# Reworked staging buffers, store and load order, taps load, and gate-bias preparation in a conv + residual + GRU kernel

A Trainium2 kernel in raw Bass, reviewed for correctness before it was run.

## The reference

~~~python
import numpy as np
import jax
import jax.numpy as jnp
def _softmax(x, axis=-1):
    return jax.nn.softmax(x, axis=axis)
def _gelu(x):
    return jax.nn.gelu(x, approximate=True)
def _silu(x):
    return jax.nn.silu(x)
def _sigmoid(x):
    return jax.nn.sigmoid(x)
def _layernorm(x, axis=-1, eps=1e-05):
    m = jnp.mean(x, axis=axis, keepdims=True)
    v = jnp.var(x, axis=axis, keepdims=True)
    return (x - m) / jnp.sqrt(v + eps)
def _scatter_add(tgt, idx, src, axis=0):
    return tgt.at[idx].add(src)
def _segment_sum(src, seg, n):
    return jax.ops.segment_sum(src, seg, n)
kernel_name = 'mk_cond_resid_d2_seqx_r4_56b5e0'
def setup_inputs(seed: int=0):
    np.random.seed(seed)
    _w = jnp.asarray
    def _rec_inputs():
        import jax
        import jax.numpy as jnp
        _rk = jax.random.key(seed)
        x = -0.000125 + 0.9999 * jax.random.normal(jax.random.fold_in(_rk, 1), (128, 64, 512), jnp.float32)
        _lenS = 64 - jax.random.randint(jax.random.fold_in(_rk, 7), (128,), 0, max(1, 64 // 4) + 1, jnp.int32)
        _lenS2 = 64 - jax.random.randint(jax.random.fold_in(_rk, 8), (128,), 0, max(1, 64 // 4) + 1, jnp.int32)
        cond_2048 = 0.000782532 + 0.100527 * jax.random.normal(jax.random.fold_in(_rk, 11), (128, 512), jnp.float32)
        return (x, cond_2048)
    x, cond_2048 = _rec_inputs()
    def _L0_cond_setup():
        import jax, jax.numpy as jnp
        import numpy as np
        key = jax.random.key(seed)
        k1, k2, k3 = jax.random.split(key, 3)
        B, L, D, K = (4, 1024, 512, 4)
        x = jax.random.normal(k1, (B, L, D), dtype=jnp.float32)
        w = jax.random.normal(k2, (K, 1, D), dtype=jnp.float32) * 0.1
        b = jax.random.normal(k3, (D,), dtype=jnp.float32) * 0.1
        return {'x': x, 'w': w, 'b': b}
    _L0_cond_all = _L0_cond_setup()
    _L0_cond_in = {k: v for k, v in _L0_cond_all.items() if k in ('b',)}
    del _L0_cond_all
    def _L1_cond_setup():
        import jax, jax.numpy as jnp
        import numpy as np
        B, T, D = (16, 128, 512)
        key = jax.random.key(seed)
        k0, k1, k2, k3 = jax.random.split(key, 4)
        scale = 1.0 / np.sqrt(D)
        return {'initial_state': jax.random.normal(k0, (B, D), jnp.float32), 'inputs': jax.random.normal(k1, (B, T, D), jnp.float32), 'W_ih': jax.random.normal(k2, (D, 3 * D), jnp.float32) * scale, 'W_hh': jax.random.normal(k3, (D, 3 * D), jnp.float32) * scale, 'b_ih': jnp.zeros((3 * D,), jnp.float32), 'b_hh': jnp.zeros((3 * D,), jnp.float32)}
    _L1_cond_all = _L1_cond_setup()
    _L1_cond_in = {k: v for k, v in _L1_cond_all.items() if k in ('W_ih', 'W_hh', 'b_ih', 'b_hh')}
    del _L1_cond_all
    return {'x': x, 'cond_2048': cond_2048, 'L0_cond_b': _L0_cond_in['b'], 'L1_cond_W_ih': _L1_cond_in['W_ih'], 'L1_cond_W_hh': _L1_cond_in['W_hh'], 'L1_cond_b_ih': _L1_cond_in['b_ih'], 'L1_cond_b_hh': _L1_cond_in['b_hh']}
def reference(x, cond_2048, L0_cond_b, L1_cond_W_ih, L1_cond_W_hh, L1_cond_b_ih, L1_cond_b_hh):
    import jax
    import jax.numpy as jnp
    def _L0_cond_ref(x, w, b):
        import jax, jax.numpy as jnp
        import numpy as np
        K = w.shape[0]
        D = x.shape[-1]
        y = jax.lax.conv_general_dilated(x, w, window_strides=(1,), padding=[(K - 1, 0)], feature_group_count=D, dimension_numbers=('NWC', 'WIO', 'NWC'))
        return y + b
    def _L1_cond_ref(initial_state, inputs, W_ih, W_hh, b_ih, b_hh):
        import jax, jax.numpy as jnp
        import numpy as np
        B, T, D = (16, 128, 512)
        def cell(h, x):
            gi = x @ W_ih + b_ih
            gh = h @ W_hh + b_hh
            i_r, i_z, i_n = jnp.split(gi, 3, axis=-1)
            h_r, h_z, h_n = jnp.split(gh, 3, axis=-1)
            r = jax.nn.sigmoid(i_r + h_r)
            z = jax.nn.sigmoid(i_z + h_z)
            n = jnp.tanh(i_n + r * h_n)
            h_new = (1.0 - z) * n + z * h
            return (h_new, h_new)
        xs = jnp.swapaxes(inputs, 0, 1)
        _, hs = jax.lax.scan(cell, initial_state, xs)
        return jnp.swapaxes(hs, 0, 1)
    x = x + _L0_cond_ref(x, cond_2048[:, None, :], L0_cond_b)
    x = x + _L1_cond_ref(cond_2048, x, L1_cond_W_ih, L1_cond_W_hh, L1_cond_b_ih, L1_cond_b_hh)
    return x
_drawn_inputs = setup_inputs
def setup_inputs(seed=0):
    import zlib
    import numpy as np
    out = dict(_drawn_inputs(seed))
    spreads = {'L1_cond_b_ih': (0.0, 0.1), 'L1_cond_b_hh': (0.0, 0.272)}
    factors = {}
    for name, (base, spread) in spreads.items():
        noise = np.random.default_rng([zlib.crc32(name.encode()), seed]).standard_normal(out[name].shape)
        drawn = base * np.exp(spread * noise) if base else spread * noise
        out[name] = jnp.asarray(drawn.astype(out[name].dtype))
    for name, factor in factors.items():
        out[name] = (out[name] * factor).astype(out[name].dtype)
    return out
~~~

## The kernel before

This version passed the check below.

~~~python
from contextlib import ExitStack
import concourse.bass as bass
from concourse import mybir
P = 128
F32 = mybir.dt.float32
F32R = mybir.dt.float32r
ALU = mybir.AluOpType
ACT = mybir.ActivationFunctionType
KW = 4
RING = 4
SLICE = 32
PIECE = 8
BANK = 512
def conv_residual_gru(
    nc: bass.Bass,
    x: bass.AP,
    taps: bass.AP,
    conv_b: bass.AP,
    w_ih: bass.AP,
    w_hh: bass.AP,
    b_ih: bass.AP,
    b_hh: bass.AP,
    out: bass.AP,
):
    B, T, D = x.shape
    K = taps.shape[0]
    NG = w_ih.shape[1]
    assert B == P and 2 * T == P and NG == 3 * D and D == 4 * P == BANK and K >= T and taps.shape[1] == D
    KB = D // P
    CH = D // (2 * P)
    GROUPS = P // SLICE
    PIECES = SLICE // PIECE
    NPIECE = CH * GROUPS * PIECES
    QUAD = 32
    QUADS = P // QUAD
    BPAIRS = BANK // P
    NBANK = CH * P // BPAIRS
    PBANKS = PIECE // BPAIRS
    STRIPS = P // SLICE
    def x_strip(k, q):
        c, g = k // 2, k % 2 * 2 + q // 2
        return c * 2 * P + q % 2 * P + g * SLICE
    R, Z, N = 0, D, 2 * D
    GROUP_BANKS = NBANK // (CH * GROUPS)
    GCOLS = T * 2 * SLICE
    xres = nc.dram_tensor("xres", [2, KB, B, T, 2 * SLICE], F32, kind="Internal").ap()
    top = [2048]
    def place(name, cols, dtype=F32, parts=P):
        t = nc.alloc_sbuf_tensor_at(name, [parts, cols], dtype, offset=top[0])
        top[0] += cols * KW
        return t
    x0_at = top[0]
    x_sb = [place(f"x_sb{c}", B * P) for c in range(CH)]
    x1_at = x0_at + B * P * KW
    toep1_at = top[0]
    top[0] += T * P * KW
    diag_at = top[0]
    diag = [place(f"diag{n}", PIECE * P) for n in range(2)]
    conv_bias = place("conv_bias", D)
    ident = place("ident", P + T)
    window_at = top[0]
    window = place("window", P + T, F32R)
    in_matrix = place("in_matrix", T)
    taps_at = top[0]
    taps_hi, taps_lo = (place(n, CH * P, F32R) for n in ("taps_hi", "taps_lo"))
    toep0_at = top[0]
    top[0] = toep1_at
    toep_span = place("toep_span", (toep0_at - toep1_at) // KW + T * P)
    to_toep0 = (toep0_at - toep1_at) // KW
    toep = [toep_span[:, to_toep0:to_toep0 + T * P], toep_span[:, 0:T * P]]
    stage_at = top[0]
    stages = [place("stage0", GCOLS)]
    assert top[0] <= nc.SBUF_PARTITION_SIZE_BYTES - 64
    QUARTER = B // 4
    assert QUARTER * P == GCOLS
    top[0] = x1_at + 2 * GCOLS * KW
    stages += [place(f"stage{n}", GCOLS) for n in (1, 2)]
    assert top[0] == toep1_at
    top[0] = x0_at
    kept = place("kept", GROUPS * GCOLS)
    top[0] = x0_at + (GROUPS - 1) * GCOLS * KW
    stages.append(place("stage3", GCOLS))
    STAGE_OF = (1, 2, 0, 3)
    assert top[0] <= x1_at
    top[0] = stage_at
    taps_sb = place("taps_sb", CH * P)
    taps_plus = place("taps_plus", CH * P)
    lag0_row = place("lag0_row", 1)
    top[0] = taps_at
    h = place("h", D)
    assert top[0] <= toep0_at
    top[0] = x0_at
    x_quads = [place(f"x_quads{n}", D) for n in range(RING)]
    xT = place("xT", D)
    assert top[0] <= x0_at + GCOLS * KW
    top[0] = window_at
    x0_stored = place("x0_stored", D // 2)
    assert top[0] <= taps_at
    top[0] = toep0_at
    raw = [place(f"w_{name}_raw", KB * NG) for name in ("ih", "hh")]
    assert top[0] <= stage_at + GCOLS * KW
    top[0] = x1_at
    hi, lo = [], []
    for name in ("ih", "hh"):
        hi.append(place(f"w_{name}_hi", KB * NG, F32R))
        lo.append(place(f"w_{name}_lo", KB * NG, F32R))
    assert top[0] <= diag_at
    top[0] = diag_at
    hT_hi, hT_lo, xT_hi, xT_lo = (place(n, D, F32R) for n in ("hT_hi", "hT_lo", "xT_hi", "xT_lo"))
    x0_kept = place("x0_kept", D // 2)
    assert top[0] <= diag_at + (2 * PIECE * P + D) * KW
    top[0] = toep0_at
    xt = [place(f"xt{n}", D) for n in range(RING)]
    bias_ih, bias_hh = place("bias_ih", NG), place("bias_hh", NG)
    assert top[0] <= toep0_at + KB * NG * KW
    out_t = [place(f"out_t{n}", D) for n in range(RING)]
    pre_r, pre_z, r, z, n_gate = (place(n, D) for n in ("pre_r", "pre_z", "r", "z", "n_gate"))
    new_h, new_x, reset_h, pre_n = (place(n, D) for n in ("new_h", "new_x", "reset_h", "pre_n"))
    h_less_n = place("h_less_n", D)
    assert top[0] <= stage_at + GCOLS * KW
    def stage(g):
        if g >= GROUPS:
            return kept[:, (g - GROUPS) * GCOLS:(g - GROUPS + 1) * GCOLS]
        return stages[STAGE_OF[g]][:, :]
    ctx = ExitStack()
    with ctx:
        bank = [ctx.enter_context(nc.psum_tensor(f"bank{n}", [P, BANK], F32)) for n in range(8)]
        ps_r, ps_z, ps_in, ps_hn, ps_xT, ps_hT = bank[:6]
        def sem(name):
            return ctx.enter_context(nc.semaphore(name))
        taps_loaded = sem("taps_loaded")
        lag0_row_set = sem("lag0_row_set")
        taps_plus_ready = sem("taps_plus_ready")
        taps_hi_ready = sem("taps_hi_ready")
        taps_lo_ready = sem("taps_lo_ready")
        window_ready = sem("window_ready")
        in_matrix_set = sem("in_matrix_set")
        x_loaded = [sem(f"x_loaded{c}") for c in range(CH)]
        shift_done = sem("shift_done")
        toep_even_ready = sem("toep_even_ready")
        toep_odd_ready = sem("toep_odd_ready")
        bias_loaded = sem("bias_loaded")
        diag_zeroed = sem("diag_zeroed")
        ident_set = sem("ident_set")
        diag_ready = sem("diag_ready")
        conv_done = sem("conv_done")
        stage_ready = sem("stage_ready")
        xres_stored = [sem(f"xres_stored{g}") for g in range(CH * GROUPS)]
        early_stored = sem("early_stored")
        raw_loaded = [sem(f"raw_loaded_{name}") for name in ("ih", "hh")]
        w_hi_ready = sem("w_hi_ready")
        w_lo_ready = sem("w_lo_ready")
        h0_loaded = sem("h0_loaded")
        x0_stored_loaded = sem("x0_stored_loaded")
        x0_kept_ready = sem("x0_kept_ready")
        gate_bias_loaded = sem("gate_bias_loaded")
        bias_rz_ready = sem("bias_rz_ready")
        xt_loaded = [sem(f"xt_loaded{n}") for n in range(RING)]
        x_quads_loaded = [sem(f"x_quads_loaded{n}") for n in range(RING)]
        xT0_done = sem("xT0_done")
        xT_ready = sem("xT_ready")
        xT_hi_ready = sem("xT_hi_ready")
        xT_lo_ready = sem("xT_lo_ready")
        hT_done = sem("hT_done")
        hT_hi_ready = sem("hT_hi_ready")
        hT_lo_ready = sem("hT_lo_ready")
        gi_done = sem("gi_done")
        gh_r_done = sem("gh_r_done")
        gh_n_done = sem("gh_n_done")
        gh_z_done = sem("gh_z_done")
        new_x_ready = sem("new_x_ready")
        pre_r_ready = sem("pre_r_ready")
        r_ready = sem("r_ready")
        new_h_ready = sem("new_h_ready")
        reset_h_ready = sem("reset_h_ready")
        pre_n_ready = sem("pre_n_ready")
        n_ready = sem("n_ready")
        h_less_n_ready = sem("h_less_n_ready")
        pre_z_ready = sem("pre_z_ready")
        z_ready = sem("z_ready")
        z_part_ready = sem("z_part_ready")
        h_ready = sem("h_ready")
        out_ready = sem("out_ready")
        out_stored = [sem(f"out_stored{n}") for n in range(RING)]
        ROUNDS = T // RING
        assert T % RING == 0 and ROUNDS >= 3
        def rounds(eng, first, body):
            if first:
                for u in range(RING):
                    body(0, u)
            with eng.Fori(1 if first else 0, ROUNDS - 1) as i:
                for u in range(RING):
                    body(i, u)
            for u in range(RING):
                body(ROUNDS - 1, u)
        def last(i, u):
            return not isinstance(i, bass.RuntimeValue) and i == ROUNDS - 1 and u == RING - 1
        def split_order(which):
            parts = [(k, g) for k in range(KB) for g in (R, Z, N)] if which == 0 else \
                    [(k, g) for g in (R, N, Z) for k in range(KB)]
            return [slice(k * NG + g, k * NG + g + D) for k, g in parts]
        block = ctx.enter_context(nc.Block())
        def to_toeplitz(copy, u):
            first = toep_span[:, u * P:(u + 1) * P]
            both = bass.AP(first.tensor, first.offset, [first.ap[0], [to_toep0, CH], [1, P]])
            return copy(both, bank[u % 8][:, 0:CH * P].rearrange("p (c i) -> p c i", c=CH), in_matrix[:, u:u + 1])
        def load_taps(eng, c):
            for half in range(2):
                ch = (2 * c + half) * P
                eng.dma_start(taps_sb[half * T:(half + 1) * T, (1 - c) * P:(2 - c) * P],
                              taps[K - T:K, ch:ch + P]).then_inc(taps_loaded, 16)
        @block.sync
        def _(sp):
            def load_x(c, b0, b1):
                for half in range(2):
                    ch = (2 * c + half) * P
                    sp.dma_start(
                        x_sb[c][half * T:(half + 1) * T, b0 * P:b1 * P].rearrange("s (b i) -> s b i", i=P),
                        x[b0:b1, :, ch:ch + P].rearrange("b s i -> s b i"),
                    ).then_inc(x_loaded[c], 16)
            def store_group(g):
                sp.wait_ge(stage_ready, (g + 1) * GROUP_BANKS)
                sp.dma_start(xres[g % 2, g // 2].rearrange("b u e -> b (u e)"), stage(g)).then_inc(xres_stored[g], 16)
            load_taps(sp, 0)
            load_x(0, 0, B)
            load_x(1, 0, 2 * QUARTER)
            store_group(0)
            store_group(1)
            sp.wait_ge(xres_stored[0], 16)
            load_x(1, 2 * QUARTER, 3 * QUARTER)
            sp.wait_ge(xres_stored[1], 16)
            load_x(1, 3 * QUARTER, B)
            store_group(2)
            store_group(3)
            def store_times(g, u0, u1, done):
                columns = slice(u0 * 2 * SLICE, u1 * 2 * SLICE)
                sp.dma_start(xres[g % 2, g // 2, :, u0:u1, :].rearrange("b u e -> b (u e)"),
                             stage(g)[:, columns]).then_inc(done, 16)
            store_group(GROUPS)
            sp.wait_ge(diag_ready, NPIECE // CH)
            sp.wait_ge(xres_stored[2], 16)
            for which, w in enumerate((w_ih, w_hh)):
                for k in range(KB):
                    for q in range(STRIPS):
                        row = k * P + q * SLICE if which else x_strip(k, q)
                        sp.dma_start(raw[which][q * SLICE:(q + 1) * SLICE, k * NG:(k + 1) * NG],
                                     w[row:row + SLICE, :]).then_inc(raw_loaded[which], 16)
            def load_xt(u, back):
                for g in range(2):
                    sp.dma_start(
                        xt[u][:, :].rearrange("b (k g e) -> b g k e", k=KB, g=2)[:, g],
                        xres[g, :, :, bass.ds(back, 1), :].rearrange("k b o e -> b k (o e)"),
                    ).then_inc(xt_loaded[u], 16)
            def load_x_quads(u, back):
                for q in range(QUADS):
                    g, e = q // 2, q % 2 * SLICE
                    sp.dma_start(
                        x_quads[u][q * QUAD:(q + 1) * QUAD, :].rearrange("p (w a) -> p w a", a=SLICE),
                        xres[g, :, :, bass.ds(back, 1), e:e + SLICE].rearrange("k (Q p) o a -> p (k Q) (o a)", Q=QUADS),
                    ).then_inc(x_quads_loaded[u], 16)
            sp.dma_start(h[:, :], taps).then_inc(h0_loaded, 16)
            sp.wait_ge(xres_stored[3], 16)
            for g in range(2):
                sp.dma_start(x0_stored[:, :].rearrange("b (k g e) -> b g k e", g=2, e=2 * SLICE)[:, g],
                             xres[g, 0:KB // CH, :, T - 1, :].rearrange("k b e -> b k e")).then_inc(x0_stored_loaded, 16)
            late_groups = range(GROUPS + 1, CH * GROUPS)
            sp.wait_ge(stage_ready, NBANK)
            for g in late_groups:
                store_times(g, T - RING, T, early_stored)
            sp.wait_ge(early_stored, 16 * len(late_groups))
            sp.wait_ge(xres_stored[GROUPS], 16)
            sp.wait_ge(x0_kept_ready, 1)
            load_x_quads(1, T - 2)
            sp.wait_ge(w_lo_ready, KB * 3)
            for b, bias in ((b_ih, bias_ih), (b_hh, bias_hh)):
                sp.dma_start(bias[:, :], b.partition_broadcast(P)).then_inc(gate_bias_loaded, 16)
            load_xt(0, T - 1)
            load_x_quads(2, T - 3)
            load_xt(1, T - 2)
            load_x_quads(3, T - 4)
            for t in (2, 3):
                load_xt(t, T - 1 - t)
            for g in late_groups:
                store_times(g, 0, T - RING, xres_stored[g])
            for g in late_groups:
                sp.wait_ge(xres_stored[g], 16)
            def step(i, u):
                sp.wait_ge(out_ready, i * RING + u + 1)
                t = i * RING + u
                sp.dma_start(out[:, bass.ds(t, 1), :].rearrange("b o d -> b (o d)"),
                             out_t[u][:, :]).then_inc(out_stored[u], 16)
                if isinstance(i, bass.RuntimeValue) or i < ROUNDS - 1:
                    load_xt(u, T - 1 - RING - u - i * RING)
                    load_x_quads(u, T - 1 - RING - u - i * RING)
            rounds(sp, False, step)
            for u in range(RING):
                sp.wait_ge(out_stored[u], 16 * ROUNDS)
        @block.gpsimd
        def _(pool):
            def ones_where(out, base, pattern):
                return nc.gpsimd.affine_select(out=out, in_=out, compare_op=ALU.not_equal, fill=1.0, base=base,
                                               pattern=pattern, channel_multiplier=1)
            nc.gpsimd.memset(lag0_row[:, :], 0.0).then_inc(lag0_row_set, 1)
            for n in range(2):
                pool.wait_ge(lag0_row_set, n + 1)
                ones_where(lag0_row[:, :], 1 - (n + 1) * T, [[0, 1]]).then_inc(lag0_row_set, 1)
            nc.gpsimd.memset(ident[:, :], 0.0).then_inc(ident_set, 1)
            pool.wait_ge(ident_set, 1)
            ones_where(ident[:, :], 0, [[-1, P + T]]).then_inc(ident_set, 1)
            nc.gpsimd.memset(in_matrix[:, :], 1.0).then_inc(in_matrix_set, 1)
            pool.wait_ge(in_matrix_set, 1)
            nc.gpsimd.affine_select(out=in_matrix[0:T, :], in_=in_matrix[0:T, :], compare_op=ALU.is_ge, fill=0.0,
                                    base=T - 1, pattern=[[-1, T]], channel_multiplier=-1).then_inc(in_matrix_set, 1)
            pool.wait_ge(in_matrix_set, 2)
            for n in range(2):
                nc.gpsimd.memset(diag[n][:, :], 0.0).then_inc(diag_zeroed, 1)
        @block.scalar
        def _(act):
            load_taps(act, 1)
            act.dma_start(conv_bias[:, :], conv_b.partition_broadcast(P)).then_inc(bias_loaded, 16)
            act.wait_ge(ident_set, 2)
            nc.scalar.activation(window[:, :], ident[:, :], ACT.Copy).then_inc(window_ready, 1)
            act.wait_ge(taps_plus_ready, 1)
            nc.scalar.activation(taps_hi[:, :], taps_plus[:, :], ACT.Copy).then_inc(taps_hi_ready, 1)
            act.wait_ge(in_matrix_set, 2)
            for u in range(0, T, 2):
                act.wait_ge(shift_done, u + 1)
                to_toeplitz(lambda o, i, m: nc.scalar.activation(o, i, ACT.Identity, scale=m),
                            u).then_inc(toep_even_ready, 1)
            act.wait_ge(diag_zeroed, 2)
            for p in range(NPIECE):
                c, i0 = p // (NPIECE // CH), p % (NPIECE // CH) * PIECE
                if p == 0:
                    act.wait_ge(toep_even_ready, T // 2)
                    act.wait_ge(toep_odd_ready, T // 2)
                if p >= 2:
                    act.wait_ge(conv_done, (p - 1) * PBANKS)
                for half in range(2):
                    rows = slice(half * T, (half + 1) * T)
                    m = nc.scalar.activation(
                        diag[p % 2][rows, :].rearrange("s (i h u) -> s i h u", i=PIECE, h=2)[:, :, half, :],
                        toep[c][rows].rearrange("s (u i) -> s i u", u=T)[:, i0:i0 + PIECE, :], ACT.Copy)
                m.then_inc(diag_ready, 1)
            act.wait_ge(conv_done, NBANK)
            for which in range(2):
                act.wait_ge(raw_loaded[which], 16 * KB * STRIPS)
                for n, cols in enumerate(split_order(which)):
                    nc.scalar.activation(hi[which][:, cols], raw[which][:, cols], ACT.Copy).then_inc(w_hi_ready, 1)
                    if which == 0 and n == 2:
                        act.wait_ge(xT0_done, 1)
                        nc.scalar.activation(xT_hi[:, :], ps_xT[:, :], ACT.Copy).then_inc(xT_hi_ready, 1)
                        act.wait_ge(hT_done, 1)
                        nc.scalar.activation(hT_hi[:, :], ps_hT[:, :], ACT.Copy).then_inc(hT_hi_ready, 1)
            def step(i, u):
                t = i * RING + u
                act.wait_ge(pre_r_ready, t + 1)
                nc.scalar.activation(r[:, :], pre_r[:, :], ACT.Sigmoid).then_inc(r_ready, 1)
                if not last(i, u):
                    act.wait_ge(xT_ready, t + 1)
                    nc.scalar.activation(xT_hi[:, :], xT[:, :], ACT.Copy).then_inc(xT_hi_ready, 1)
                act.wait_ge(pre_n_ready, t + 1)
                nc.scalar.activation(n_gate[:, :], pre_n[:, :], ACT.Tanh).then_inc(n_ready, 1)
                act.wait_ge(pre_z_ready, t + 1)
                nc.scalar.activation(z[:, :], pre_z[:, :], ACT.Sigmoid).then_inc(z_ready, 1)
                if not last(i, u):
                    act.wait_ge(hT_done, t + 2)
                    nc.scalar.activation(hT_hi[:, :], ps_hT[:, :], ACT.Copy).then_inc(hT_hi_ready, 1)
            rounds(act, False, step)
        @block.vector
        def _(dve):
            dve.wait_ge(taps_loaded, 16 * 2 * CH)
            dve.wait_ge(lag0_row_set, 3)
            nc.vector.tensor_scalar(taps_plus[:, :], taps_sb[:, :], lag0_row[:, 0:1], None,
                                    ALU.add).then_inc(taps_plus_ready, 1)
            dve.wait_ge(taps_hi_ready, 1)
            nc.vector.tensor_tensor(taps_lo[:, :], taps_plus[:, :], taps_hi[:, :].bitcast(F32),
                                    ALU.subtract).then_inc(taps_lo_ready, 1)
            dve.wait_ge(in_matrix_set, 2)
            for u in range(1, T, 2):
                dve.wait_ge(shift_done, u + 1)
                to_toeplitz(lambda o, i, m: nc.vector.tensor_scalar(o, i, m, None, ALU.mult),
                            u).then_inc(toep_odd_ready, 1)
            dve.wait_ge(bias_loaded, 16)
            def low_part(lo_out, full, hi_in, hi_ready, lo_ready, count):
                dve.wait_ge(hi_ready, count)
                nc.vector.tensor_tensor(lo_out[:, :], full[:, :], hi_in[:, :].bitcast(F32),
                                        ALU.subtract).then_inc(lo_ready, 1)
            for m in range(NBANK):
                g, i0 = m // GROUP_BANKS, m % GROUP_BANKS * BPAIRS
                c = g // GROUPS
                dve.wait_ge(conv_done, m + 1)
                if i0 == 0 and g == GROUPS - 1:
                    dve.wait_ge(conv_done, (g + 1) * GROUP_BANKS)
                if i0 == 0 and g == CH * GROUPS - 1:
                    dve.wait_ge(xres_stored[GROUPS - 1], 16)
                i1 = (g % GROUPS) * SLICE + i0
                bias = conv_bias[:, c * 2 * P:(c + 1) * 2 * P].rearrange("b (h i) -> b i h", h=2)
                nc.vector.tensor_tensor(
                    stage(g).rearrange("b (u h i) -> b i h u", h=2, i=SLICE)[:, i0:i0 + BPAIRS],
                    bank[m % 8][:, :].rearrange("b (i h u) -> b i h u", i=BPAIRS, h=2),
                    bias[:, i1:i1 + BPAIRS, :].unsqueeze(3).to_broadcast([P, BPAIRS, 2, T]),
                    ALU.add,
                ).then_inc(stage_ready, 1)
            dve.wait_ge(stage_ready, NBANK)
            nc.vector.tensor_copy(
                x0_kept[:, :].rearrange("b (g e) -> b g e", g=GROUPS),
                kept[:, :].rearrange("b (g u e) -> b g u e", g=GROUPS, u=T)[:, :, T - 1, :],
            ).then_inc(x0_kept_ready, 1)
            for which in range(2):
                for n, cols in enumerate(split_order(which)):
                    dve.wait_ge(w_hi_ready, which * KB * 3 + n + 1)
                    nc.vector.tensor_tensor(lo[which][:, cols], raw[which][:, cols], hi[which][:, cols].bitcast(F32),
                                            ALU.subtract).then_inc(w_lo_ready, 1)
                    if which == 0 and n == 2:
                        low_part(xT_lo, ps_xT, xT_hi, xT_hi_ready, xT_lo_ready, 1)
                    if which == 0 and n == 5:
                        low_part(hT_lo, ps_hT, hT_hi, hT_hi_ready, hT_lo_ready, 1)
            dve.wait_ge(gate_bias_loaded, 32)
            nc.vector.tensor_tensor(bias_ih[:, 0:N], bias_ih[:, 0:N], bias_hh[:, 0:N],
                                    ALU.add).then_inc(bias_rz_ready, 1)
            dve.wait_ge(bias_rz_ready, 1)
            def step(i, u):
                t = i * RING + u
                dve.wait_ge(gi_done, t + 1)
                nc.vector.tensor_tensor(new_x[:, :], ps_in[:, :], bias_ih[:, N:NG], ALU.add).then_inc(new_x_ready, 1)
                if not last(i, u):
                    nxt = (u + 1) % RING
                    dve.wait_ge(x_quads_loaded[nxt], 16 * QUADS * (i + 1))
                    dve.wait_ge(xT_lo_ready, t + 1)
                    nc.vector.transpose(xT[:, :], x_quads[nxt][:, :]).then_inc(xT_ready, 1)
                dve.wait_ge(gh_r_done, t + 1)
                nc.vector.tensor_tensor(pre_r[:, :], ps_r[:, :], bias_ih[:, R:R + D], ALU.add).then_inc(pre_r_ready, 1)
                if not last(i, u):
                    low_part(xT_lo, xT, xT_hi, xT_hi_ready, xT_lo_ready, t + 2)
                dve.wait_ge(gh_n_done, t + 1)
                nc.vector.tensor_tensor(new_h[:, :], ps_hn[:, :], bias_hh[:, N:NG], ALU.add).then_inc(new_h_ready, 1)
                dve.wait_ge(new_h_ready, t + 1)
                dve.wait_ge(r_ready, t + 1)
                nc.vector.tensor_tensor(reset_h[:, :], new_h[:, :], r[:, :], ALU.mult).then_inc(reset_h_ready, 1)
                dve.wait_ge(reset_h_ready, t + 1)
                nc.vector.tensor_tensor(pre_n[:, :], reset_h[:, :], new_x[:, :], ALU.add).then_inc(pre_n_ready, 1)
                dve.wait_ge(n_ready, t + 1)
                nc.vector.tensor_tensor(h_less_n[:, :], h[:, :], n_gate[:, :],
                                        ALU.subtract).then_inc(h_less_n_ready, 1)
                dve.wait_ge(gh_z_done, t + 1)
                nc.vector.tensor_tensor(pre_z[:, :], ps_z[:, :], bias_ih[:, Z:Z + D], ALU.add).then_inc(pre_z_ready, 1)
                dve.wait_ge(h_less_n_ready, t + 1)
                dve.wait_ge(z_ready, t + 1)
                nc.vector.tensor_tensor(h_less_n[:, :], z[:, :], h_less_n[:, :], ALU.mult).then_inc(z_part_ready, 1)
                dve.wait_ge(z_part_ready, t + 1)
                nc.vector.tensor_tensor(h[:, :], n_gate[:, :], h_less_n[:, :], ALU.add).then_inc(h_ready, 1)
                dve.wait_ge(h_ready, t + 1)
                dve.wait_ge(xt_loaded[u], 32 * (i + 1))
                if isinstance(i, bass.RuntimeValue) or i > 0:
                    dve.wait_ge(out_stored[u], 16 * i)
                for c in range(CH):
                    m = nc.vector.tensor_tensor(
                        out_t[u][:, c * 2 * P:(c + 1) * 2 * P].rearrange("b (h g i) -> b h g i", h=2, g=GROUPS),
                        xt[u][:, c * 2 * P:(c + 1) * 2 * P].rearrange("b (g h i) -> b h g i", h=2, g=GROUPS),
                        h[:, c * 2 * P:(c + 1) * 2 * P].rearrange("b (h g i) -> b h g i", h=2, g=GROUPS),
                        ALU.add)
                m.then_inc(out_ready, 1)
                if not last(i, u):
                    low_part(hT_lo, ps_hT, hT_hi, hT_hi_ready, hT_lo_ready, t + 2)
            dve.wait_ge(h0_loaded, 16)
            rounds(dve, True, step)
        @block.tensor
        def _(pe):
            pe.wait_ge(window_ready, 1)
            pe.wait_ge(taps_lo_ready, 1)
            for u in range(T):
                if u >= 8:
                    pe.wait_ge(toep_odd_ready if u % 2 else toep_even_ready, (u - 8) // 2 + 1)
                for part in (taps_hi, taps_lo):
                    mm = nc.tensor.matmul(bank[u % 8][:, 0:CH * P], window[:, u:u + P], part[:, :],
                                          start=part is taps_hi, stop=part is taps_lo)
                mm.then_inc(shift_done, 1)
            pe.wait_ge(toep_even_ready, T // 2)
            pe.wait_ge(toep_odd_ready, T // 2)
            for p in range(NPIECE):
                c, i0 = p // (NPIECE // CH), p % (NPIECE // CH) * PIECE
                if i0 == 0:
                    pe.wait_ge(x_loaded[c], 16 * 6 if c else 16 * 2)
                pe.wait_ge(diag_ready, p + 1)
                for j in range(PIECE):
                    m = (p * PIECE + j) // BPAIRS
                    if j % BPAIRS == 0 and m >= 8:
                        pe.wait_ge(stage_ready, m - 7)
                    mm = nc.tensor.matmul(
                        bank[m % 8][:, j % BPAIRS * P:(j % BPAIRS + 1) * P],
                        x_sb[c][:, :].rearrange("s (b i) -> s i b", b=B)[:, i0 + j, :],
                        diag[p % 2][:, j * P:(j + 1) * P], start=True, stop=True)
                    if j % BPAIRS == BPAIRS - 1:
                        mm.then_inc(conv_done, 1)
            def transpose(psum, done, block_of):
                for k in range(KB):
                    mm = nc.tensor.transpose(psum[:, k * P:(k + 1) * P], block_of(k), ident[:, 0:P])
                mm.then_inc(done, 1)
            def h_block(k):
                return h[:, k * P:(k + 1) * P]
            def block_product(psum, part_hi, part_lo, which, gate, k, start, stop):
                rows = slice(k * P, (k + 1) * P)
                cols = slice(k * NG + gate, k * NG + gate + D)
                for n, (a, w) in enumerate(((part_hi, hi), (part_hi, lo), (part_lo, hi))):
                    mm = nc.tensor.matmul(psum[:, :], a[:, rows], w[which][:, cols],
                                          start=start and n == 0, stop=stop and n == 2)
                return mm
            def product(psum, part_hi, part_lo, which, gate, start, stop):
                for k in range(KB):
                    mm = block_product(psum, part_hi, part_lo, which, gate, k,
                                       start and k == 0, stop and k == KB - 1)
                return mm
            def x_product(psum, gate, stop):
                return product(psum, xT_hi, xT_lo, 0, gate, True, stop)
            def h_product(psum, gate, start):
                return product(psum, hT_hi, hT_lo, 1, gate, start, True)
            pe.wait_ge(ident_set, 2)
            pe.wait_ge(h0_loaded, 16)
            pe.wait_ge(stage_ready, NBANK - 2)
            transpose(ps_hT, hT_done, h_block)
            pe.wait_ge(stage_ready, NBANK)
            pe.wait_ge(x0_stored_loaded, 32)
            pe.wait_ge(x0_kept_ready, 1)
            transpose(ps_xT, xT0_done,
                      lambda k: (x0_stored, x0_kept)[k // 2][:, k % 2 * P:(k % 2 + 1) * P])
            pe.wait_ge(xT_lo_ready, 1)
            for k in range(KB):
                pe.wait_ge(w_lo_ready, 3 * (k + 1))
                for psum, gate, stop in ((ps_r, R, False), (ps_z, Z, False), (ps_in, N, True)):
                    mm = block_product(psum, xT_hi, xT_lo, 0, gate, k, k == 0, stop and k == KB - 1)
            mm.then_inc(gi_done, 1)
            def weights_ready(i, u, gate):
                if not isinstance(i, bass.RuntimeValue) and i == 0 and u == 0:
                    pe.wait_ge(w_lo_ready, KB * (3 + (R, N, Z).index(gate) + 1))
            def step(i, u):
                t = i * RING + u
                pe.wait_ge(hT_lo_ready, t + 1)
                weights_ready(i, u, R)
                h_product(ps_r, R, False).then_inc(gh_r_done, 1)
                weights_ready(i, u, N)
                h_product(ps_hn, N, True).then_inc(gh_n_done, 1)
                weights_ready(i, u, Z)
                h_product(ps_z, Z, False).then_inc(gh_z_done, 1)
                if not last(i, u):
                    pe.wait_ge(xT_lo_ready, t + 2)
                    pe.wait_ge(pre_r_ready, t + 1)
                    x_product(ps_r, R, False)
                    pe.wait_ge(new_x_ready, t + 1)
                    x_product(ps_in, N, True)
                    pe.wait_ge(h_ready, t + 1)
                    transpose(ps_hT, hT_done, h_block)
                    pe.wait_ge(pre_z_ready, t + 1)
                    x_product(ps_z, Z, False).then_inc(gi_done, 1)
            rounds(pe, True, step)
_INS = ["x", "cond_2048", "L0_cond_b", "L1_cond_W_ih", "L1_cond_W_hh", "L1_cond_b_ih", "L1_cond_b_hh"]
_OUTS = [((128, 64, 512), "float32")]
def kernel(**inputs):
    import numpy as _np
    import concourse.bacc as _bacc
    from concourse import mybir as _mybir
    from concourse.bass_utils import run_bass_kernel_spmd as _run
    nc = _bacc.Bacc("TRN2", target_bir_lowering=False, num_devices=1, dynamic_dma_scratch_size=1024)
    arrays, args = {}, []
    for name in _INS:
        a = _np.ascontiguousarray(inputs[name])
        arrays[f"in_{name}_dram"] = a
        args.append(nc.dram_tensor(f"in_{name}_dram", a.shape, _mybir.dt.from_np(a.dtype), kind="ExternalInput").ap())
    for i, (shape, dtype) in enumerate(_OUTS):
        dt = _mybir.dt.from_np(_np.dtype(dtype))
        args.append(nc.dram_tensor(f"out_{i}_dram", shape, dt, kind="ExternalOutput").ap())
    conv_residual_gru(nc, *args)
    r = _run(nc, [arrays], core_ids=[0])
    return r.results[0]["out_0_dram"]
~~~

## The change

The change shortens the stretch between the convolution and the recurrence. Groups 0 and 2 now share `stage0`, so three quarters of the second x half can load at once; group 1 is stored in two pieces and the last quarter follows in two pieces behind it. The `w_ih` load moves ahead of the group 4 store, and `b_ih` is loaded early into space freed by `kept`. GpSimd now forms the summed r/z bias in its own tile `bias_rz`, off the Vector queue, and the taps arrive in two DMAs instead of four.

~~~diff
--- before.py
+++ after.py
@@ -72,16 +72,16 @@
     stages = [place("stage0", GCOLS)]
     assert top[0] <= nc.SBUF_PARTITION_SIZE_BYTES - 64
     QUARTER = B // 4
     assert QUARTER * P == GCOLS
-    top[0] = x1_at + 2 * GCOLS * KW
-    stages += [place(f"stage{n}", GCOLS) for n in (1, 2)]
+    top[0] = x1_at + 3 * GCOLS * KW
+    stages.append(place("stage1", GCOLS))
     assert top[0] == toep1_at
     top[0] = x0_at
     kept = place("kept", GROUPS * GCOLS)
     top[0] = x0_at + (GROUPS - 1) * GCOLS * KW
-    stages.append(place("stage3", GCOLS))
-    STAGE_OF = (1, 2, 0, 3)
+    stages.append(place("stage2", GCOLS))
+    STAGE_OF = (0, 1, 0, 2)
     assert top[0] <= x1_at
     top[0] = stage_at
     taps_sb = place("taps_sb", CH * P)
     taps_plus = place("taps_plus", CH * P)
@@ -91,8 +91,9 @@
     assert top[0] <= toep0_at
     top[0] = x0_at
     x_quads = [place(f"x_quads{n}", D) for n in range(RING)]
     xT = place("xT", D)
+    bias_ih = place("bias_ih", NG)
     assert top[0] <= x0_at + GCOLS * KW
     top[0] = window_at
     x0_stored = place("x0_stored", D // 2)
     assert top[0] <= taps_at
@@ -110,11 +111,12 @@
     x0_kept = place("x0_kept", D // 2)
     assert top[0] <= diag_at + (2 * PIECE * P + D) * KW
     top[0] = toep0_at
     xt = [place(f"xt{n}", D) for n in range(RING)]
-    bias_ih, bias_hh = place("bias_ih", NG), place("bias_hh", NG)
+    bias_hh = place("bias_hh", NG)
     assert top[0] <= toep0_at + KB * NG * KW
     out_t = [place(f"out_t{n}", D) for n in range(RING)]
+    bias_rz = place("bias_rz", N)
     pre_r, pre_z, r, z, n_gate = (place(n, D) for n in ("pre_r", "pre_z", "r", "z", "n_gate"))
     new_h, new_x, reset_h, pre_n = (place(n, D) for n in ("new_h", "new_x", "reset_h", "pre_n"))
     h_less_n = place("h_less_n", D)
     assert top[0] <= stage_at + GCOLS * KW
@@ -145,16 +147,18 @@
         diag_ready = sem("diag_ready")
         conv_done = sem("conv_done")
         stage_ready = sem("stage_ready")
         xres_stored = [sem(f"xres_stored{g}") for g in range(CH * GROUPS)]
+        group1_stored = [sem(f"group1_stored{n}") for n in range(2)]
         early_stored = sem("early_stored")
         raw_loaded = [sem(f"raw_loaded_{name}") for name in ("ih", "hh")]
         w_hi_ready = sem("w_hi_ready")
         w_lo_ready = sem("w_lo_ready")
         h0_loaded = sem("h0_loaded")
         x0_stored_loaded = sem("x0_stored_loaded")
         x0_kept_ready = sem("x0_kept_ready")
-        gate_bias_loaded = sem("gate_bias_loaded")
+        bias_ih_loaded = sem("bias_ih_loaded")
+        bias_hh_loaded = sem("bias_hh_loaded")
         bias_rz_ready = sem("bias_rz_ready")
         xt_loaded = [sem(f"xt_loaded{n}") for n in range(RING)]
         x_quads_loaded = [sem(f"x_quads_loaded{n}") for n in range(RING)]
         xT0_done = sem("xT0_done")
@@ -203,13 +207,12 @@
         def to_toeplitz(copy, u):
             first = toep_span[:, u * P:(u + 1) * P]
             both = bass.AP(first.tensor, first.offset, [first.ap[0], [to_toep0, CH], [1, P]])
             return copy(both, bank[u % 8][:, 0:CH * P].rearrange("p (c i) -> p c i", c=CH), in_matrix[:, u:u + 1])
-        def load_taps(eng, c):
-            for half in range(2):
-                ch = (2 * c + half) * P
-                eng.dma_start(taps_sb[half * T:(half + 1) * T, (1 - c) * P:(2 - c) * P],
-                              taps[K - T:K, ch:ch + P]).then_inc(taps_loaded, 16)
+        def load_taps(eng, half):
+            for_both = taps[K - T:K, :].rearrange("s (c h i) -> s h c i", c=CH, h=2)[:, half]
+            eng.dma_start(taps_sb[half * T:(half + 1) * T, :].rearrange("s (c i) -> s c i", c=CH),
+                          for_both).then_inc(taps_loaded, 16)
         @block.sync
         def _(sp):
             def load_x(c, b0, b1):
                 for half in range(2):
@@ -220,32 +223,33 @@
                     ).then_inc(x_loaded[c], 16)
             def store_group(g):
                 sp.wait_ge(stage_ready, (g + 1) * GROUP_BANKS)
                 sp.dma_start(xres[g % 2, g // 2].rearrange("b u e -> b (u e)"), stage(g)).then_inc(xres_stored[g], 16)
-            load_taps(sp, 0)
-            load_x(0, 0, B)
-            load_x(1, 0, 2 * QUARTER)
-            store_group(0)
-            store_group(1)
-            sp.wait_ge(xres_stored[0], 16)
-            load_x(1, 2 * QUARTER, 3 * QUARTER)
-            sp.wait_ge(xres_stored[1], 16)
-            load_x(1, 3 * QUARTER, B)
-            store_group(2)
-            store_group(3)
             def store_times(g, u0, u1, done):
                 columns = slice(u0 * 2 * SLICE, u1 * 2 * SLICE)
                 sp.dma_start(xres[g % 2, g // 2, :, u0:u1, :].rearrange("b u e -> b (u e)"),
                              stage(g)[:, columns]).then_inc(done, 16)
-            store_group(GROUPS)
+            load_taps(sp, 0)
+            load_x(0, 0, B)
+            load_x(1, 0, 3 * QUARTER)
+            store_group(0)
+            sp.wait_ge(stage_ready, 2 * GROUP_BANKS)
+            for n in range(2):
+                store_times(1, n * T // 2, (n + 1) * T // 2, group1_stored[n])
+            for n in range(2):
+                sp.wait_ge(group1_stored[n], 16)
+                load_x(1, 3 * QUARTER + n * QUARTER // 2, 3 * QUARTER + (n + 1) * QUARTER // 2)
+            store_group(2)
+            store_group(3)
             sp.wait_ge(diag_ready, NPIECE // CH)
             sp.wait_ge(xres_stored[2], 16)
-            for which, w in enumerate((w_ih, w_hh)):
+            def load_weights(which, w):
                 for k in range(KB):
                     for q in range(STRIPS):
                         row = k * P + q * SLICE if which else x_strip(k, q)
                         sp.dma_start(raw[which][q * SLICE:(q + 1) * SLICE, k * NG:(k + 1) * NG],
                                      w[row:row + SLICE, :]).then_inc(raw_loaded[which], 16)
+            load_weights(0, w_ih)
             def load_xt(u, back):
                 for g in range(2):
                     sp.dma_start(
                         xt[u][:, :].rearrange("b (k g e) -> b g k e", k=KB, g=2)[:, g],
@@ -262,19 +266,21 @@
             sp.wait_ge(xres_stored[3], 16)
             for g in range(2):
                 sp.dma_start(x0_stored[:, :].rearrange("b (k g e) -> b g k e", g=2, e=2 * SLICE)[:, g],
                              xres[g, 0:KB // CH, :, T - 1, :].rearrange("k b e -> b k e")).then_inc(x0_stored_loaded, 16)
+            store_group(GROUPS)
+            load_weights(1, w_hh)
+            sp.wait_ge(xres_stored[GROUPS], 16)
+            sp.wait_ge(x0_kept_ready, 1)
+            sp.dma_start(bias_ih[:, :], b_ih.partition_broadcast(P)).then_inc(bias_ih_loaded, 16)
             late_groups = range(GROUPS + 1, CH * GROUPS)
             sp.wait_ge(stage_ready, NBANK)
             for g in late_groups:
                 store_times(g, T - RING, T, early_stored)
             sp.wait_ge(early_stored, 16 * len(late_groups))
-            sp.wait_ge(xres_stored[GROUPS], 16)
-            sp.wait_ge(x0_kept_ready, 1)
             load_x_quads(1, T - 2)
             sp.wait_ge(w_lo_ready, KB * 3)
-            for b, bias in ((b_ih, bias_ih), (b_hh, bias_hh)):
-                sp.dma_start(bias[:, :], b.partition_broadcast(P)).then_inc(gate_bias_loaded, 16)
+            sp.dma_start(bias_hh[:, :], b_hh.partition_broadcast(P)).then_inc(bias_hh_loaded, 16)
             load_xt(0, T - 1)
             load_x_quads(2, T - 3)
             load_xt(1, T - 2)
             load_x_quads(3, T - 4)
@@ -313,15 +319,18 @@
                                     base=T - 1, pattern=[[-1, T]], channel_multiplier=-1).then_inc(in_matrix_set, 1)
             pool.wait_ge(in_matrix_set, 2)
             for n in range(2):
                 nc.gpsimd.memset(diag[n][:, :], 0.0).then_inc(diag_zeroed, 1)
+            pool.wait_ge(bias_ih_loaded, 16)
+            pool.wait_ge(bias_hh_loaded, 16)
+            nc.gpsimd.tensor_tensor(bias_rz[:, :], bias_ih[:, 0:N], bias_hh[:, 0:N], ALU.add).then_inc(bias_rz_ready, 1)
         @block.scalar
         def _(act):
             load_taps(act, 1)
             act.dma_start(conv_bias[:, :], conv_b.partition_broadcast(P)).then_inc(bias_loaded, 16)
             act.wait_ge(ident_set, 2)
             nc.scalar.activation(window[:, :], ident[:, :], ACT.Copy).then_inc(window_ready, 1)
-            act.wait_ge(taps_plus_ready, 1)
+            act.wait_ge(taps_plus_ready, CH)
             nc.scalar.activation(taps_hi[:, :], taps_plus[:, :], ACT.Copy).then_inc(taps_hi_ready, 1)
             act.wait_ge(in_matrix_set, 2)
             for u in range(0, T, 2):
                 act.wait_ge(shift_done, u + 1)
@@ -367,12 +376,13 @@
                     nc.scalar.activation(hT_hi[:, :], ps_hT[:, :], ACT.Copy).then_inc(hT_hi_ready, 1)
             rounds(act, False, step)
         @block.vector
         def _(dve):
-            dve.wait_ge(taps_loaded, 16 * 2 * CH)
+            dve.wait_ge(taps_loaded, 16 * 2)
             dve.wait_ge(lag0_row_set, 3)
-            nc.vector.tensor_scalar(taps_plus[:, :], taps_sb[:, :], lag0_row[:, 0:1], None,
-                                    ALU.add).then_inc(taps_plus_ready, 1)
+            for c in range(CH):
+                nc.vector.tensor_scalar(taps_plus[:, (1 - c) * P:(2 - c) * P], taps_sb[:, c * P:(c + 1) * P],
+                                        lag0_row[:, 0:1], None, ALU.add).then_inc(taps_plus_ready, 1)
             dve.wait_ge(taps_hi_ready, 1)
             nc.vector.tensor_tensor(taps_lo[:, :], taps_plus[:, :], taps_hi[:, :].bitcast(F32),
                                     ALU.subtract).then_inc(taps_lo_ready, 1)
             dve.wait_ge(in_matrix_set, 2)
@@ -388,8 +398,10 @@
             for m in range(NBANK):
                 g, i0 = m // GROUP_BANKS, m % GROUP_BANKS * BPAIRS
                 c = g // GROUPS
                 dve.wait_ge(conv_done, m + 1)
+                if i0 == 0 and g == 2:
+                    dve.wait_ge(xres_stored[0], 16)
                 if i0 == 0 and g == GROUPS - 1:
                     dve.wait_ge(conv_done, (g + 1) * GROUP_BANKS)
                 if i0 == 0 and g == CH * GROUPS - 1:
                     dve.wait_ge(xres_stored[GROUPS - 1], 16)
@@ -414,12 +426,8 @@
                     if which == 0 and n == 2:
                         low_part(xT_lo, ps_xT, xT_hi, xT_hi_ready, xT_lo_ready, 1)
                     if which == 0 and n == 5:
                         low_part(hT_lo, ps_hT, hT_hi, hT_hi_ready, hT_lo_ready, 1)
-            dve.wait_ge(gate_bias_loaded, 32)
-            nc.vector.tensor_tensor(bias_ih[:, 0:N], bias_ih[:, 0:N], bias_hh[:, 0:N],
-                                    ALU.add).then_inc(bias_rz_ready, 1)
-            dve.wait_ge(bias_rz_ready, 1)
             def step(i, u):
                 t = i * RING + u
                 dve.wait_ge(gi_done, t + 1)
                 nc.vector.tensor_tensor(new_x[:, :], ps_in[:, :], bias_ih[:, N:NG], ALU.add).then_inc(new_x_ready, 1)
@@ -427,10 +435,12 @@
                     nxt = (u + 1) % RING
                     dve.wait_ge(x_quads_loaded[nxt], 16 * QUADS * (i + 1))
                     dve.wait_ge(xT_lo_ready, t + 1)
                     nc.vector.transpose(xT[:, :], x_quads[nxt][:, :]).then_inc(xT_ready, 1)
+                if not isinstance(i, bass.RuntimeValue) and i == 0 and u == 0:
+                    dve.wait_ge(bias_rz_ready, 1)
                 dve.wait_ge(gh_r_done, t + 1)
-                nc.vector.tensor_tensor(pre_r[:, :], ps_r[:, :], bias_ih[:, R:R + D], ALU.add).then_inc(pre_r_ready, 1)
+                nc.vector.tensor_tensor(pre_r[:, :], ps_r[:, :], bias_rz[:, R:R + D], ALU.add).then_inc(pre_r_ready, 1)
                 if not last(i, u):
                     low_part(xT_lo, xT, xT_hi, xT_hi_ready, xT_lo_ready, t + 2)
                 dve.wait_ge(gh_n_done, t + 1)
                 nc.vector.tensor_tensor(new_h[:, :], ps_hn[:, :], bias_hh[:, N:NG], ALU.add).then_inc(new_h_ready, 1)
@@ -442,9 +452,9 @@
                 dve.wait_ge(n_ready, t + 1)
                 nc.vector.tensor_tensor(h_less_n[:, :], h[:, :], n_gate[:, :],
                                         ALU.subtract).then_inc(h_less_n_ready, 1)
                 dve.wait_ge(gh_z_done, t + 1)
-                nc.vector.tensor_tensor(pre_z[:, :], ps_z[:, :], bias_ih[:, Z:Z + D], ALU.add).then_inc(pre_z_ready, 1)
+                nc.vector.tensor_tensor(pre_z[:, :], ps_z[:, :], bias_rz[:, Z:Z + D], ALU.add).then_inc(pre_z_ready, 1)
                 dve.wait_ge(h_less_n_ready, t + 1)
                 dve.wait_ge(z_ready, t + 1)
                 nc.vector.tensor_tensor(h_less_n[:, :], z[:, :], h_less_n[:, :], ALU.mult).then_inc(z_part_ready, 1)
                 dve.wait_ge(z_part_ready, t + 1)
@@ -462,8 +472,9 @@
                 m.then_inc(out_ready, 1)
                 if not last(i, u):
                     low_part(hT_lo, ps_hT, hT_hi, hT_hi_ready, hT_lo_ready, t + 2)
             dve.wait_ge(h0_loaded, 16)
+            dve.wait_ge(bias_ih_loaded, 16)
             rounds(dve, True, step)
         @block.tensor
         def _(pe):
             pe.wait_ge(window_ready, 1)
@@ -479,9 +490,9 @@
             pe.wait_ge(toep_odd_ready, T // 2)
             for p in range(NPIECE):
                 c, i0 = p // (NPIECE // CH), p % (NPIECE // CH) * PIECE
                 if i0 == 0:
-                    pe.wait_ge(x_loaded[c], 16 * 6 if c else 16 * 2)
+                    pe.wait_ge(x_loaded[c], 16 * 2 * (3 if c else 1))
                 pe.wait_ge(diag_ready, p + 1)
                 for j in range(PIECE):
                     m = (p * PIECE + j) // BPAIRS
                     if j % BPAIRS == 0 and m >= 8:
~~~

## The check

The check is the build for the chip, then a run in the instruction-level simulator with its race detector on. The run must end, and the outputs must be finite and agree with the reference within bounds. The ways it can end:

A. it passes
B. a data race: two accesses to the same memory (SBUF, PSUM or DRAM) that nothing orders, a PSUM bank conflict among them
C. a semaphore race: a wait that different increments can meet, or an increment or clear that is not ordered with a wait and can change what the wait sees
D. deadlock or hang: instructions wait on each other for ever, whether the build finds the cycle, the simulator stops, or the run times out
E. NaN or inf turns up in an output or on the way
F. wrong values: finite, but they differ from the reference by more than the check allows
G. a read of memory that was never written or still holds another tile's data, or an access out of bounds
H. the build refuses the kernel: no space, an operand or instruction that the hardware rules do not allow, or a check of the builder such as low-precision accumulation
I. the chip stops the program with an error

## The review, before the run

Byte offsets follow from `place`: x0_at 2048, x1_at 67584, toep1_at 133120, diag_at 165888, taps_at 177920, toep0_at 179968, stage_at 212736, end of `stage0` 229120.

**Least trusted: `bias_rz` against `raw[1]`.** Both are laid out from toep0_at.
- `raw[0]` takes relative bytes 0–24576 and `raw[1]` takes 24576–49152.
- In the new layout `xt` takes 0–8192, `bias_hh` 8192–14336 and `out_t` 14336–22528.
- `bias_rz` has `N` = 1024 columns, so it takes 22528–26624. Its last 2048 bytes are `raw[1][:, 0:512]`.
- The assert `top[0] <= toep0_at + KB * NG * KW` stands before `out_t`, so it does not cover `bias_rz`.

GpSimd writes `bias_rz` after only `pool.wait_ge(bias_ih_loaded, 16)` and `pool.wait_ge(bias_hh_loaded, 16)`. The `bias_hh` DMA is issued after `sp.wait_ge(w_lo_ready, KB * 3)`, which is 12. Those twelve splits are all of `raw[0]`.

`split_order(1)` begins with (k=0, R), columns 0:512. These are exactly the overlapped bytes. Scalar reads them for the 13th `w_hi_ready` and Vector reads them for the 13th `w_lo_ready`. No wait on GpSimd's path covers either read.

The older code was safe because Vector itself wrote everything past `raw[0]`, or released Scalar to write it, after its own last split. Moving the sum to GpSimd removed that program order. In time the bias DMA probably lands after the 13th split, so values would likely be right, but nothing orders the accesses.

**`stage0` reuse.** Group 0 overlays `taps_sb`, `taps_plus` and `lag0_row`. Their readers finish before `taps_lo_ready`, which PE awaits before any `conv_done`. Group 2 overwrites group 0 only after `dve.wait_ge(xres_stored[0], 16)`. Safe.

**`stage1` and the last quarter of x.** Columns 0–2048 of `stage1` are batches 96–111, and `group1_stored[0]` covers exactly times 0–31. The second half matches as well. `load_x(1, 0, 3 * QUARTER)` ends where `stage1` begins. `x_loaded[1]` gets six DMAs, 96, and PE waits for `16 * 2 * 3`. Safe.

**DRAM `xres`.** SP no longer waits on `xres_stored[0]`. Vector does, before group 2, and SP then waits for `stage_ready` 24, so the order holds transitively. Nothing awaits `xres_stored[1]`; group 1 uses `group1_stored`.

**`bias_ih`.** `x_quads` + `xT` + `bias_ih` is 8192 + 2048 + 6144 = 16384, exactly `kept`'s first group. The load follows `xres_stored[GROUPS]` and `x0_kept_ready`, so both readers are done. Vector waits for `bias_ih_loaded` before its first `new_x`.

**`bias_hh`.** It lies inside `raw[0]` and loads after 12 splits. Vector's read of its N part follows `bias_rz_ready`, which follows `bias_hh_loaded`. Safe.

**Taps.** Source channel c·256 + half·128 + i lands at column c·128 + i, and the two `tensor_scalar` calls swap the halves into the old order. There are two DMAs, 32, matching `16 * 2`; Scalar waits for `CH` increments.

**Deadlock.** SP's moved waits need `stage_ready` 40, `x0_kept_ready` and 12 splits. None needs a later SP instruction. Vector's wait at group 2 needs only `store_group(0)`, which needs `stage_ready` 8.

**Space and operands.** The last tile ends at 227072, below 229120. GpSimd touches only SBUF. Numerics are unchanged.

A 14%, B 79%, C 1%, D 2%, E 0.5%, F 1.5%, G 0.5%, H 1%, I 0.5%

Forecast: B.

## The result

The version failed with a data race.

~~~text
RaceCondition: Single-core race (core 0)
WRITE(new_x_102) without proper synchronization with prior op READ(w_hh_raw_76) which is DVE instruction #125, but this WRITE is only synchronized with DVE instructions through #114.
Prior Instruction I-939 : DVE TensorTensor wait:S[w_hi_ready]>=23 out=[dt.float32r@w_hh_lo_80_set+3584:[[6144, 128], [1, 512]]] in=[dt.float32@w_hh_raw_76_set+3584:[[6144, 128], [1, 512]], dt.float32@w_hh_hi_79_set+3584:[[6144, 128], [1, 512]]] op=AluOpType.subtract  update:S[w_lo_ready]++1
Current Instruction I-945 : DVE TensorTensor wait:S[gi_done]>=1 out=[dt.float32@new_x_102_set:[[512, 128], [1, 512]]] in=[dt.float32@bank2_set:[[512, 128], [1, 512]], dt.float32@bias_ih_73_set+1024:[[1536, 128], [1, 512]]] op=AluOpType.add  update:S[new_x_ready]++1
~~~

## The repair

A later version passed the same check. Against the failing version:

~~~diff
--- before.py
+++ after.py
@@ -112,10 +112,9 @@
     assert top[0] <= diag_at + (2 * PIECE * P + D) * KW
     top[0] = toep0_at
     xt = [place(f"xt{n}", D) for n in range(RING)]
-    bias_hh = place("bias_hh", NG)
+    bias_hh, bias_rz = place("bias_hh", NG), place("bias_rz", N)
     assert top[0] <= toep0_at + KB * NG * KW
     out_t = [place(f"out_t{n}", D) for n in range(RING)]
-    bias_rz = place("bias_rz", N)
     pre_r, pre_z, r, z, n_gate = (place(n, D) for n in ("pre_r", "pre_z", "r", "z", "n_gate"))
     new_h, new_x, reset_h, pre_n = (place(n, D) for n in ("new_h", "new_x", "reset_h", "pre_n"))
     h_less_n = place("h_less_n", D)
@@ -474,6 +473,7 @@
                     low_part(hT_lo, ps_hT, hT_hi, hT_hi_ready, hT_lo_ready, t + 2)
             dve.wait_ge(h0_loaded, 16)
             dve.wait_ge(bias_ih_loaded, 16)
+            dve.wait_ge(w_lo_ready, 2 * KB * 3)
             rounds(dve, True, step)
         @block.tensor
         def _(pe):
~~~

## Which parts matter

Each of these was run through the same check:

- only the part of the repair at lines 115 to 118 (from `bias_hh = place("bias_hh", NG)`) of the failing version: failed with a data race, as before
- only the part of the repair at lines 477 to 477 (from `rounds(dve, True, step)`) of the failing version: failed with a data race ("RaceCondition: Single-core race (core 0) / WRITE(bias_rz_95) without proper synchronization with prior op READ(w_hh_raw_76) which is DVE instruction #115, but this WRITE is only synchronized with DVE instructions through #114. / Prior Instruction I-919 : DVE TensorTensor wait:S[w_hi_ready]>=13 out=[dt.float32r@w_hh_lo_80_set:[[6144, 128], [1, 512]]] in=[dt.float32@w_hh_raw_76_set:[[6144, 128], [1, 512]], dt.float32@w_hh_hi_79_set:[[6144, 128], [1, 512]]] op=AluOpType.subtract  update:S[w_lo_ready]++1")

## Why

The fault is an overlay whose guard was removed. `raw[1]` holds `w_hh` and lies at bytes 24576–49152 from toep0_at. In the failing layout `bias_rz` takes 22528–26624, then come ten tiles of 2048 bytes: `pre_r` at 26624, up to `new_h` at 36864 and `new_x` at 38912–40960. `new_x` therefore covers `raw[1]` bytes 14336–16384, which are columns 3584:4096.

`split_order(1)` runs `(k, g) for g in (R, N, Z) for k in range(KB)`. Its eleventh part is k=2, gate Z: 2·1536 + 512 = 3584. Counting the 12 splits of `w_ih` first, this is the 23rd split. It matches the printed `wait:S[w_hi_ready]>=23` and `+3584`.

The write to `new_x` in the first trip follows the waits on `h0_loaded`, `bias_ih_loaded` and `gi_done`. The furthest of these is `gi_done`: PE reaches it after `pe.wait_ge(w_lo_ready, 3 * (k + 1))`, which is 12 at k=3. The other run's message gives the split with `w_hi_ready>=13` as DVE #115. So #114 is the 12th split and #125 the 23rd, and "only synchronized with DVE instructions through #114" is exactly that 12.

The earlier version also laid `new_x` over `raw[1]`. There Vector summed the biases after its last split and then ran `dve.wait_ge(bias_rz_ready, 1)`. That wait on its own increment came behind all 24 splits and ordered every later Vector write. The change moved the sum to GpSimd and dropped the wait. The new `dve.wait_ge(bias_rz_ready, 1)` stands after the `new_x` write, and its chain through GpSimd and `bias_hh_loaded` reaches only `w_lo_ready` 12.

There is a second race. `bias_rz` covers `raw[1][:, 0:512]`, read by the 13th split, and GpSimd's write is also ordered only through the 12th.

The repair has two parts, and the runs show that both are needed.

- `dve.wait_ge(w_lo_ready, 2 * KB * 3)` waits for all 24 splits before `rounds(dve, True, step)`. It orders `new_x`. By the offsets it also orders `pre_r`, which overlays columns 512:1024, the 21st split, while `gh_r_done` covers only 16 (a `pre_r` report was not run). Alone, this line leaves the `bias_rz` race against #115.
- Placing `bias_rz` after `bias_hh` puts it at 14336–18432, inside `raw[0]`, whose 12 splits SP awaits before loading `bias_hh`. The assert, which itself did not move, now stands after it and covers it. `pre_r` and all later tiles keep their offsets, so alone this part failed as before.

The placement is a real cure for the `bias_rz` race, since `bias_rz` no longer takes any byte of `raw[1]`. It puts `out_t3` on 24576–26624 instead, but Vector writes that tile after the new wait. The wait adds a real completion order between instructions of one engine; whether the chip needs it for this pair is not shown.

The taps load, the staging reuse, the two-piece group 1 store and the reordered loads are untouched by the repair, and the repaired version passed with them.

It is not settled why the detector named `new_x` before `bias_rz` when both races were present.

## On a chip

For the reported pair nothing shown proves harm: the write follows the read on one engine with the 24th split between them, and the Trainium skill's page on VectorE reports stale data for a read after a write without a semaphore, not for this direction. The `bias_rz` overlap crosses engines, so by the code GpSimd could overwrite the first `w_hh` block before Scalar or Vector reads it. Whether the timing on a chip ever allows that was not run.

## The review in hindsight

The letter was right. The deciding step was laying the tiles out in bytes and finding `bias_rz` past the end of `raw[0]`, guarded only by `w_lo_ready` 12. The run with only the wait added reported exactly that race, against the 13th split.

It was not the race the tool named first. The review says "The older code was safe because Vector itself wrote everything past `raw[0]`, or released Scalar to write it, after its own last split", and then "Moving the sum to GpSimd removed that program order". This takes program order on Vector as enough. The order came from the deleted `dve.wait_ge(bias_rz_ready, 1)`, a wait on Vector's own last increment.

Carrying the byte table ten tiles further would have shown `new_x` at 38912, on `raw[1]` columns 3584:4096, and `pre_r` on columns 512:1024. Setting these against `gi_done` (12 splits) and `gh_r_done` (16 splits) shows Vector's own writes unordered with its 23rd and 21st splits. A fix of the named place alone would still have failed.

## What to carry to other kernels

When a computation moves to another engine, list every wait deleted with it and every later access that wait ordered, including the old engine's own reuse of overlaid memory. Program order on one engine did not satisfy this race detector; a wait on that engine's own completion semaphore did. When a tile is added to a hand-placed overlay, recompute the byte ranges, see which assert covers the new tile, and compare each first write with the count its waits really reach. Expect several races behind one message: here each half of the repair alone still failed.
